# A change to a kernel

A Trainium2 kernel in raw Bass. Each change is traced through the code before it is run; then its result is given, and at the end why.

## The inputs

From the reference program:

~~~python
kernel_name = 'mk_xattn_ffn_d1_seqx_r8_9e0a65'
~~~

The reference program's inputs, by name, type and shape:

~~~text
x: float32 [32, 56, 256]
ctx_1024: float32 [32, 1500, 128]
L0_xattn_Wq: float32 [256, 256]
L0_xattn_bq: float32 [256]
L0_xattn_Wk: float32 [128, 256]
L0_xattn_bk: float32 [256]
L0_xattn_Wv: float32 [128, 256]
L0_xattn_bv: float32 [256]
L0_xattn_Wkv_dca: float32 [128, 512]
L0_xattn_bkv_dca: float32 [512]
L0_xattn_qn_w: float32 [16]
L0_xattn_qn_b: float32 [16]
L0_xattn_kn_w: float32 [16]
L0_xattn_kn_b: float32 [16]
L0_xattn_kn_dca_w: float32 [16]
L0_xattn_kn_dca_b: float32 [16]
L0_xattn_Wo: float32 [256, 256]
L0_xattn_bo: float32 [256]
L0_ffn_Wr: float32 [256, 32]
L0_ffn_Wg: float32 [32, 256, 176]
L0_ffn_Wu: float32 [32, 256, 176]
L0_ffn_Wd: float32 [32, 176, 256]
L0_ffn_Wsg: float32 [256, 704]
L0_ffn_Wsu: float32 [256, 704]
L0_ffn_Wsd: float32 [704, 256]
L0_ffn_Wse: float32 [256, 1]
~~~

## The kernel

This version passes the check below. Parts that the changes do not touch are left out, as marked.

~~~python
from contextlib import ExitStack
import numpy as np
import concourse.bass as bass
from concourse import mybir
F32 = mybir.dt.float32
BF16 = mybir.dt.bfloat16
U32 = mybir.dt.uint32
ALU = mybir.AluOpType
ACT = mybir.ActivationFunctionType
AX = mybir.AxisListType
B, S1, D = 32, 56, 256
SK, DY = 1500, 128
DCA = 16
H, HD = 16, 16
# ... lines 15 to 17 left out
MAIN = SK - DCA
KT = 12
REST = MAIN - (KT - 1) * 128
DROW = 96
DCOL = (KT - 1) * 128 + DROW
KW = DCOL + DCA
KP = KT * 128
VW = 66
PAIRS = H // 2
PR = 2 * S1
SLOT = 1536
E, CAP = 32, 32
F, FH = 176, 88
FS, FC = 704, 6
EPS_ATTN, EPS_LN = 1e-6, 1e-5
SCALE = HD ** -0.5
# ... lines 34 to 40 stand in the diff
    SCORES = KEYS + ("V0", "V1", "M0") + tuple(f"S{j}" for j in range(8))
    DROPPED = [("O1",), (), ("Y",), KEYS, SCORES, SCORES + ("M1", "O0") + tuple(f"E{j}" for j in range(8))]
    @classmethod
    def units(cls, s, kind):
        return [u for u in cls.BODY[s] if u not in cls.DROPPED[kind]]
# ... lines 46 to 50 left out
    def body(cls, unit, b, kind):
        s = 0 if unit in cls.BODY[0] else 1
        n = len(cls.PROLOGUE[s]) + cls.units(s, kind).index(unit)
        if kind == cls.FIRST:
            return s, n
        n += len(cls.units(s, cls.FIRST)) - len(cls.BODY[s])
        if kind == cls.FULL:
            return s, n + len(cls.BODY[s]) * b
        return s, n + len(cls.BODY[s]) * (B - 3) + sum(len(cls.units(s, k)) for k in range(cls.NO_CONTEXT, kind))
# ... lines 60 to 70 left out
        self.sb = lambda name, shape, dt=F32: ctx.enter_context(nc.sbuf_tensor(name, shape, dt))
        self.ctxT = self.sb("ctxT", [128, G, T])
        self.ident = self.sb("ident", [128, 128])
class AttentionShared:
    def __init__(self, env, ctx):
        def sb(name, shape, dt=F32):
            return ctx.enter_context(env.nc.sbuf_tensor(name, shape, dt))
# ... lines 78 to 86 left out
def project_queries(env, sh):
    nc, a = env.nc, env.a
    with ExitStack() as ctx:
        def sb(name, shape, dt=F32):
            return ctx.enter_context(nc.sbuf_tensor("q_" + name, shape, dt))
        def sem(name):
            return ctx.enter_context(nc.semaphore("q_" + name))
# ... lines 94 to 114 left out
        slot = [ctx.enter_context(nc.psum_tensor(f"qslot{i}", [128, SLOT], F32)) for i in range(2)]
# ... lines 116 to 133 left out
        def _(sp):
            sp.dma_start(x[:], a["x"].rearrange("b s d -> (b s) d").rearrange("(n p) d -> p n d", p=128)).then_inc(x_loaded, 16)
            def const(dst, src):
                sp.dma_start(dst, src).then_inc(consts_loaded, 16)
# ... lines 138 to 188 left out
        def _(act):
            act.preload_act_table_set("natural_log_exp_and_others")
            def rstd_start(k, src, dst):
                act.wait_ge(centred, k + 1)
                act.activation(dst, src, ACT.Square).then_inc(squared, 1)
                act.wait_ge(var_done, k + 1)
                act.activation(lnv[k][:], var[k][:], ACT.Ln).then_inc(ln_done, 1)
                act.wait_ge(ln_done, k + 1)
                act.activation(rstd[k][:], lnv[k][:], ACT.Exp, scale=-0.5).then_inc(r0_done, 1)
            rstd_start(0, xn[:], sqx[:])
            for unit in range(3):
                act.wait_ge(full, unit + 1)
                act.activation(xnT[:, unit * SLOT:unit * SLOT + cols(unit)], slot[unit % 2][:, 0:cols(unit)],
                               ACT.Copy).then_inc(free, 1)
# ... lines 203 to 214 left out
        def _(dve):
            step = [0]
            def chain(ins):
                step[0] += 1
                ins.then_inc(chain_done, 1)
                dve.wait_ge(chain_done, step[0])
            def normalise(k, sq, n, eps, values):
                dve.wait_ge(squared, k + 1)
                chain(dve.tensor_reduce(tmp[k][:], sq, AX.X, ALU.add))
                dve.tensor_scalar(var[k][:], tmp[k][:], 1.0 / n, eps, ALU.mult, ALU.add).then_inc(var_done, 1)
# ... lines 225 to 233 left out
            dve.scalar_tensor_tensor(out=xn[:], in0=mean_x[:].unsqueeze(2).broadcast_to([128, NT, D]), scalar=-1.0 / D,
                                     in1=x[:], op0=ALU.mult, op1=ALU.add).then_inc(centred, 1)
# ... lines 236 to 238 left out
            for k, w in enumerate(mats):
                last = dve.tensor_reduce(means[:, k, :], w, AX.X, ALU.add)
            chain(last)
            for k, w in enumerate(mats):
                last = dve.scalar_tensor_tensor(out=w, in0=means[:, k, :].unsqueeze(2).broadcast_to([128, H, HD]),
# ... lines 244 to 252 left out
            for unit in range(3, 6):
                n0, n1 = 6 * (unit - 3), min(6 * (unit - 3) + 6, NT)
                dve.wait_ge(full, unit + 1)
                ins = dve.tensor_tensor(q[:, n0:n1].rearrange("p n h d -> p n (h d)"),
                                        slot[unit % 2][:, 0:(n1 - n0) * D].rearrange("p (n f) -> p n f", f=D),
                                        bq[:].rearrange("p h d -> p (h d)").unsqueeze(1).broadcast_to([128, n1 - n0, D]),
                                        ALU.add)
                ins.then_inc(free, 1)
            dve.wait_ge(free, 6)
            dve.memset(mean_x[:], 0.0).then_inc(centred, 1)
            normalise(1, sqx[:].rearrange("p n (h d) -> p (n h) d", d=HD), HD, EPS_ATTN,
                      q[:].rearrange("p n h d -> p (n h) d"))
            dve.wait_ge(free, 9)
            for i in range(2):
                dve.wait_ge(q_hi_done, i + 1)
                dve.scalar_tensor_tensor(out=q_parts[:, 1, :, i, :], in0=qT[:].rearrange("p g (b q) -> p (g b) q", q=S1),
                                         scalar=pair_row[:, i:i + 1], in1=q_parts[:, 0, :, i, :], op0=ALU.mult,
                                         op1=ALU.subtract).then_inc(q_lo_done, 1)
def attention(env, sh):
    nc, a = env.nc, env.a
    with ExitStack() as ctx:
        def sb(name, shape, dt=F32):
            return ctx.enter_context(nc.sbuf_tensor("a_" + name, shape, dt))
        def sem(name):
            return ctx.enter_context(nc.semaphore("a_" + name))
        ident = env.ident
        wkv, bk, bk_last, ln_cols = sh.wkv, sh.bk, sh.bk_last, sh.ln_cols
        pair_out, fold, sel, v_bias = sh.pair_out, sh.fold, sh.sel, sh.v_bias
        q_pack = [sb(f"q_pack{i}", [128, PAIRS, PR], BF16) for i in range(2)]
        kf = [sb(f"kf{g}", [128, KP]) for g in range(G)]
        k_parts = [sb(f"k_parts{g}", [128, 2, KP], BF16) for g in range(G)]
# ... lines 284 to 291 stand in the diff
        vals = [sb(f"vals{i}", [128, KT, PAIRS, VW], BF16) for i in range(2)]
        vals_dca = [sb(f"vals_dca{i}", [128, PAIRS, VW], BF16) for i in range(2)]
        m_in = [sb(f"m_in{i}", [128, 128]) for i in range(2)]
        m_rows = [sb(f"m_rows{i}", [128, PR], BF16) for i in range(2)]
        pt = [sb(f"pt{i}", [128, KT * PR + 16]) for i in range(4)]
        pt_lo = [sb(f"pt_lo{i}", [128, KT * PR + 16], BF16) for i in range(4)]
# ... lines 298 to 300 left out
        slot = [ctx.enter_context(nc.psum_tensor(f"slot{i}", [128, SLOT], F32)) for i in range(2)]
        acc = ctx.enter_context(nc.psum_tensor("acc", [128, PAIRS, 128], F32))
        slot_full = [sem("slot_full0"), sem("slot_full1")]
        slot_free = [sem("slot_free0"), sem("slot_free1")]
        y_loaded = sem("y_loaded")
        zeroed = sem("zeroed")
        q_loaded = [sem("q_loaded0"), sem("q_loaded1")]
        k_loaded = [[sem(f"k_loaded{i}{g}") for g in range(G)] for i in range(2)]
# ... lines 309 to 314 stand in the diff
        lo_done = sem("lo_done")
        lo_rest_done = sem("lo_rest_done")
        pv_done = [sem("pv_done0"), sem("pv_done1")]
        sq_done = sem("sq_done")
        ss_done = sem("ss_done")
# ... lines 320 to 326 left out
        zeros = [y[:, KT - 1, :], kk[:, KT - 1, :], *(t[:] for t in m_in)]
        zeros += [t[:, KT * PR:] for t in (*pt, *pt_lo)]
        zeros += [t[:, c0:c1] for t in kf for c0, c1 in ((MAIN, DCOL), (KW, KP))]
        zeros += [t[:, KT - 1] for t in vals] + [t[:] for t in vals_dca]
        ones = [t[:, 0:KT - 1, :, 32:33] for t in vals] + [t[0:REST, KT - 1, :, 32:33] for t in vals]
        ones += [t[DROW:DROW + DCA, :, 32:33] for t in vals_dca]
# ... lines 333 to 335 left out
        HALF = KT // 2
# ... lines 337 to 340 left out
        def _(sp):
            def load_y(b):
                sp.dma_start(y[:, 0:KT - 1, :], a["ctx"][b, 0:(KT - 1) * 128, :].rearrange("(p t) d -> p t d", p=128)).then_inc(y_loaded, 16)
                sp.dma_start(y[0:REST, KT - 1, :], a["ctx"][b, (KT - 1) * 128:MAIN, :]).then_inc(y_loaded, 16)
                sp.dma_start(y[DROW:DROW + DCA, KT - 1, :], a["ctx"][b, MAIN:SK, :]).then_inc(y_loaded, 16)
# ... lines 346 to 381 left out
        def _(pe):
            def put(use):
                sl, n = use
                if not (isinstance(n, int) and n == 0):
                    pe.wait_ge(slot_free[sl], n)
                return slot[sl]
            def unit_y(use, n):
                ps = put(use)
# ... lines 390 to 393 left out
            def project(use, u, kv, par):
                ps = put(use)
                w = [wkv[k][:, kv].rearrange("p h d -> p (h d)") for k in range(2)]
                for k in range(HALF):
                    t = HALF * u + k
                    out = ps[:, k * D:(k + 1) * D]
                    if t < KT - 1:
                        m = pe.matmul(out, yT[par][:, t * 128:(t + 1) * 128], w[0], start=True, stop=True)
                    else:
                        pe.matmul(out[0:DROW], yT[par][:, t * 128:t * 128 + DROW], w[0], start=True, stop=True)
                        m = pe.matmul(out[DROW:DROW + DCA], yT[par][:, DCOL:DCOL + DCA], w[1], start=True, stop=True)
                m.then_inc(slot_full[1], 1)
            def unit_k(use, u, par, y_use):
                if u == 0:
                    pe.wait_ge(slot_free[0], y_use[1] + 1)
                project(use, u, 0, par)
            def unit_kt(use, g, n):
                ps = put(use)
                pe.wait_ge(kn_ready, 2 * n + g + 1)
                for t in range(KT):
                    m = pe.transpose(ps[:, t * 128:t * 128 + 128], kk[:, t, g * 128:(g + 1) * 128], ident[:])
                m.then_inc(slot_full[0], 1)
            def unit_s(use, n, j, par):
                ps = put(use)
# ... lines 418 to 421 left out
                for c0 in range(0, KP, 512):
                    m = pe.matmul(ps[0:PR, c0:c0 + 512], q_pack[par][:, j, :], k_pack[par][:, j, c0:c0 + 512], start=True, stop=True)
                m.then_inc(slot_full[1], 1)
            def unit_m(use, n, half):
                ps = put(use)
                pe.wait_ge(m_ready, 2 * n + half + 1)
                pe.transpose(ps[:, 0:PR], m_in[half][0:PR, :], ident[0:PR, 0:PR]).then_inc(slot_full[1], 1)
            def unit_e(use, j, par, m_use):
                ps = put(use)
                if j % 4 == 0:
                    pe.wait_ge(slot_free[1], m_use[1] + 1)
                rows = m_rows[j // 4][:].unsqueeze(1)
                for h in range(3):
                    c0 = 512 * h
                    n = 4 if h < 2 else 3
                    pe.matmul(ps[:, c0:c0 + n * PR].rearrange("p (t q) -> p t q", q=PR), sel[:, j % 4, 0, :],
                              rows.broadcast_to([128, n, PR]), start=True, stop=False, skip_group_check=True)
                    if h == 2:
                        pe.matmul(ps[:, c0 + 3 * PR:c0 + 4 * PR], sel[:, j % 4, 1, :], m_rows[j // 4][:], start=False,
                                  stop=False, skip_group_check=True)
                    for k in range(4):
                        t = 4 * h + k
                        m = pe.matmul(ps[:, c0 + k * PR:c0 + (k + 1) * PR], k_pack[par][:, j, t * 128:(t + 1) * 128],
                                      q_pack[par][:, j, :], start=False, stop=True, skip_group_check=True)
                m.then_inc(slot_full[0], 1)
# ... lines 447 to 452 stand in the diff
                for t in range(KT):
                    for part, w in enumerate((hi, pt_lo[j % 4][:])):
                        pe.matmul(acc[:, j, 0:65], w[:, t * PR:t * PR + 128], vals[par][:, t, j, 0:65],
                                  start=(j % 4 == 0 and t == 0 and part == 0), stop=(t == KT - 1 and part == 1),
                                  skip_group_check=True)
                t = KT - 1
                for part, w in enumerate((hi, pt_lo[j % 4][:])):
                    w = w[:, t * PR:t * PR + 128]
                    pe.matmul(acc[:, j, 66:99], w, vals_dca[par][:, j, 0:33], start=False, stop=False, skip_group_check=True)
                    m = pe.matmul(acc[:, j, 66:98], w, vals_dca[par][:, j, 33:65], start=False, stop=(part == 1), skip_group_check=True)
                if j % 4 == 3:
                    m.then_inc(pv_done[j // 4], 1)
            def unit_o(use, b, g):
                ps = put(use)
                pe.wait_ge(o_sum[g], 2 * b + 2)
                pe.matmul(ps[:, 0:S1], o[0][0:PR, g * 128:(g + 1) * 128], fold[0:PR, :], start=True,
                          stop=True).then_inc(slot_full[0], 1)
            use = Slots.prologue
            pe.wait_ge(zeroed, N_ZEROED)
            unit_y(use("Y"), 0)
            unit_k(use("K0"), 0, 0, use("Y"))
            unit_k(use("K1"), 1, 0, None)
            unit_y(use("Y'"), 1)
            project(use("V0"), 0, 1, 0)
            project(use("V1"), 1, 1, 0)
            unit_kt(use("KT0"), 0, 0)
            unit_kt(use("KT1"), 1, 0)
            unit_k(use("K0'"), 0, 1, use("Y'"))
            unit_k(use("K1'"), 1, 1, None)
            unit_y(use("Y''"), 2)
            unit_kt(use("KT0'"), 0, 1)
            unit_kt(use("KT1'"), 1, 1)
# ... lines 485 to 488 left out
            def batch(b, par, kind=Slots.FULL):
                def use(unit):
                    return Slots.body(unit, b, kind)
                def before(unit):
                    if kind == Slots.FIRST:
                        return Slots.prologue(unit + "''" if unit == "Y" else unit)
                    return Slots.body(unit, b - 1, max(kind - 1, Slots.FULL))
                keys, scores = kind < Slots.NO_KEYS, kind < Slots.LAST
                def next_s(j):
                    if scores:
                        unit_s(use(f"S{j}"), b + 1, j, 1 - par)
                unit_e(use("E0"), 0, par, before("M0"))
# ... lines 501 to 517 stand in the diff
                unit_e(use("E4"), 4, par, use("M1"))
                pv(b, 2, par)
                if scores:
                    project(use("V1"), 1, 1, 1 - par)
                unit_e(use("E5"), 5, par, None)
                pv(b, 3, par)
                next_s(1)
                if kind <= Slots.FULL:
                    unit_y(use("Y"), b + 3)
                next_s(2)
# ... lines 528 to 546 stand in the diff
                batch(2 * i + 1, 1)
                batch(2 * i + 2, 0)
            batch(B - 3, 1, Slots.NO_CONTEXT)
            batch(B - 2, 0, Slots.NO_KEYS)
            batch(B - 1, 1, Slots.LAST)
            pv(B - 1, 7, 1)
            unit_o(Slots.body("O1", B, Slots.AFTER), B - 1, 1)
        @block.scalar
        def _(act):
            act.preload_act_table_set("natural_log_exp_and_others")
            act.wait_ge(zeroed, N_ZEROED)
            def take(use):
                act.wait_ge(slot_full[use[0]], use[1] + 1)
# ... lines 560 to 568 stand in the diff
                act.wait_ge(ln_done, n + 1)
                act.activation(rstd[:], rstd[:], ACT.Exp, scale=-0.5).then_inc(r0_ready, 1)
            def ev_kt(n, g, par, use):
                ps = take(use)
                if not isinstance(n, int) or n >= 1:
                    act.wait_ge(klo_ready, 2 * n + g - 1)
                    act.wait_ge(k_loaded[1 - par][g], packs(n - 1, 1 - par))
                act.activation(kf[g][:, 0:MAIN], ps[:, 0:MAIN], ACT.Identity, scale=ln_cols[:, 2:3], bias=ln_cols[:, 3:4])
                act.activation(kf[g][:, DCOL:KW], ps[:, DCOL:KW], ACT.Identity, scale=ln_cols[:, 4:5],
# ... lines 578 to 592 stand in the diff
                act.activation(pt[j % 4][:, 0:KT * PR].rearrange("p (h c) -> p h c", h=3),
                               ps[:].rearrange("p (h c) -> p h c", h=3)[:, :, 0:4 * PR], ACT.Exp).then_inc(slot_free[0], 1)
            def ev_o(b, g, use):
                dst = env.ctxT[:, g, b * S1:(b + 1) * S1] if isinstance(b, int) else env.ctxT[:, g, bass.ds(b * S1, S1)]
# ... lines 597 to 612 stand in the diff
            ev_kt(1, 1, 1, use("KT1'"))
            def batch(b, par, kind=Slots.FULL):
                def use(unit):
# ... lines 616 to 644 stand in the diff
            batch(0, 0, Slots.FIRST)
            with act.Fori(0, (B - 4) // 2) as i:
                batch(2 * i + 1, 1)
                batch(2 * i + 2, 0)
            batch(B - 3, 1, Slots.NO_CONTEXT)
            batch(B - 2, 0, Slots.NO_KEYS)
            batch(B - 1, 1, Slots.LAST)
            ev_o(B - 1, 1, Slots.body("O1", B, Slots.AFTER))
        @block.gpsimd
        def _(pool):
            def low_keys(n, g):
                pool.wait_ge(khi_ready, 2 * n + g + 1)
                pool.tensor_tensor(k_parts[g][:, 1], kf[g][:], k_parts[g][:, 0], ALU.subtract).then_inc(klo_ready, 1)
            def norm_keys(n, g):
                pool.wait_ge(newton, 3 * n + 3)
                k = kk[:, :, g * 128:(g + 1) * 128].rearrange("p t (h d) -> p t h d", d=HD)
                r = rstd[:].rearrange("p (t h) -> p t h", h=H)[:, :, 8 * g:8 * g + 8]
                pool.tensor_tensor(k, k, r.unsqueeze(3).broadcast_to([128, KT, 8, HD]), ALU.mult).then_inc(kn_ready, 1)
            def low_rest(j, use):
                pool.wait_ge(slot_free[0], use[1] + 1)
                hi = pt[j % 4][:].bitcast(BF16)[:, 1::2]
                c = slice(LO, KT * PR)
                pool.tensor_tensor(pt_lo[j % 4][:, c], pt[j % 4][:, c], hi[:, c], ALU.subtract).then_inc(lo_rest_done, 1)
            def add_parts(b, g):
                c = slice(g * 128, (g + 1) * 128)
                for part in (1, 2):
                    pool.wait_ge(o_chain[g], 5 * b + 5)
# ... lines 672 to 694 stand in the diff
                batch(2 * i + 2, 0)
            batch(B - 3, 1, Slots.NO_CONTEXT)
            batch(B - 2, 0, Slots.NO_KEYS)
            batch(B - 1, 1, Slots.LAST)
            add_parts(B - 1, 1)
        @block.vector
        def _(dve):
# ... lines 702 to 706 left out
            def ev_k(u, use):
                ps = slot[1]
                dve.wait_ge(slot_full[1], use[1] + 1)
                whole = HALF if u == 0 else HALF - 1
                ins = dve.tensor_tensor(kk[:, HALF * u:HALF * u + whole, :],
                                        ps[:, 0:whole * D].rearrange("p (t f) -> p t f", f=D),
                                        bk[:].unsqueeze(1).broadcast_to([128, whole, D]), ALU.add)
                if u == 1:
# ... lines 715 to 738 stand in the diff
            def newton_step(n):
                dve.wait_ge(r0_ready, n + 1)
                dve.wait_ge(var_ready, n + 1)
                dve.tensor_tensor(newt[:], rstd[:], rstd[:], ALU.mult).then_inc(newton, 1)
# ... lines 743 to 746 left out
                dve.scalar_tensor_tensor(out=rstd[:], in0=newt[:], scalar=1.5, in1=rstd[:],
                                         op0=ALU.add, op1=ALU.mult).then_inc(newton, 1)
            def maxima(n, j, use):
                ps, half, jj = slot[1], j // 4, j % 4
                dve.wait_ge(slot_full[1], use[1] + 1)
                dve.tensor_reduce(m_in[half][0:PR, jj:jj + 1], ps[0:PR, 0:MAIN], AX.X, ALU.max, negate=True).then_inc(max_done, 1)
                dve.tensor_reduce(m_in[half][0:PR, 4 + jj:5 + jj], ps[0:PR, DCOL:KW], AX.X, ALU.max, negate=True).then_inc(slot_free[1], 1)
                if jj == 3:
                    dve.wait_ge(slot_free[1], use[1] + 1)
                    dve.tensor_copy(m_in[half][0:PR, 32:40], m_in[half][0:PR, 0:8]).then_inc(m_ready, 1)
            def max_rows(n, half, use):
                ps, rows = slot[1], m_rows[half]
                dve.wait_ge(slot_full[1], use[1] + 1)
                dve.tensor_copy(rows[:], ps[:, 0:PR]).then_inc(m_chain, 1)
                dve.wait_ge(m_chain, 2 * n + half + 1)
                dve.tensor_tensor(rows[32:40], ps[32:40, 0:PR], rows[32:40], ALU.subtract).then_inc(slot_free[1], 1)
            def low(j, use):
                dve.wait_ge(slot_free[0], use[1] + 1)
                hi = pt[j % 4][:].bitcast(BF16)[:, 1::2]
                dve.tensor_tensor(pt_lo[j % 4][:, 0:LO], pt[j % 4][:, 0:LO], hi[:, 0:LO], ALU.subtract).then_inc(lo_done, 1)
            def output(b, g):
                at, pairs = slice(g * 128, (g + 1) * 128), slice(4 * g, 4 * g + 4)
                dve.wait_ge(pv_done[g], b + 1)
                dve.reciprocal(rtotal[g][0:PR], acc[0:PR, pairs, 32:99:66]).then_inc(o_chain[g], 1)
                dve.wait_ge(o_chain[g], 5 * b + 1)
                dve.tensor_tensor(coef[g][0:PR], rtotal[g][0:PR].unsqueeze(3).broadcast_to([PR, 4, 2, 2]),
                                  pair_out[0:PR].unsqueeze(1).unsqueeze(1).broadcast_to([PR, 4, 2, 2]), ALU.mult).then_inc(o_chain[g], 1)
                dve.wait_ge(o_chain[g], 5 * b + 2)
                for part, (c0, k) in enumerate(((0, 0), (33, 0), (66, 1))):
                    dve.tensor_tensor(o[part][0:PR, at].rearrange("p (j i d) -> p j i d", i=2, d=HD),
                                      acc[0:PR, pairs, c0:c0 + 32].rearrange("p j (i d) -> p j i d", d=HD),
                                      coef[g][0:PR, :, k, :].unsqueeze(3).broadcast_to([PR, 4, 2, HD]), ALU.mult).then_inc(o_chain[g], 1)
            use = Slots.prologue
            ev_k(0, use("K0"))
            ev_k(1, use("K1"))
# ... lines 782 to 789 stand in the diff
            sums(1, 0)
            sums(1, 1)
            variances(1)
            newton_step(1)
            for j in range(PAIRS):
                maxima(0, j, use(f"S{j}"))
                if j == 3:
                    max_rows(0, 0, use("M0"))
            def batch(b, par, kind=Slots.FULL):
                def use(unit):
                    return Slots.body(unit, b, kind)
                keys, scores = kind < Slots.NO_KEYS, kind < Slots.LAST
# ... lines 802 to 837 stand in the diff
                low(7, use("E7"))
                for j in (5, 6, 7):
                    next_max(j)
            batch(0, 0, Slots.FIRST)
            with dve.Fori(0, (B - 4) // 2) as i:
                batch(2 * i + 1, 1)
                batch(2 * i + 2, 0)
            batch(B - 3, 1, Slots.NO_CONTEXT)
            batch(B - 2, 0, Slots.NO_KEYS)
            batch(B - 1, 1, Slots.LAST)
            output(B - 1, 1)
def feed_forward(env):
    nc = env.nc
    with ExitStack() as ctx:
        def sb(name, shape, dt=F32):
            return ctx.enter_context(nc.sbuf_tensor(name, shape, dt))
# ... lines 854 to 857 left out
class FfnShared:
# ... lines 859 to 868 left out
    def load(self, sp, a, q, par):
        for c in range(2):
            for k, name in enumerate(("Wg", "Wu")):
                sp.dma_start(self.w_up[par][:, c, :, k * F:(k + 1) * F],
                             a[name][bass.ds(q * 4, 4), c * 128:(c + 1) * 128, :].rearrange("e k f -> k e f")
                             if not isinstance(q, int) else
# ... lines 875 to 882 left out
def shared_expert(env, sh):
    nc, a = env.nc, env.a
    with ExitStack() as ctx:
        def sb(name, shape, dt=F32):
            return ctx.enter_context(nc.sbuf_tensor("s_" + name, shape, dt))
        def sem(name):
            return ctx.enter_context(nc.semaphore("s_" + name))
        x, ident = env.x, env.ident
        sq = env.ctxT[:].rearrange("p g t -> p (g t)").rearrange("p (n d) -> p n d", d=D)
# ... lines 892 to 910 left out
        before = sb("before", [128, 128])
# ... lines 912 to 951 left out
        def _(sp):
# ... lines 953 to 956 left out
            ):
                sp.dma_start(dst, src).then_inc(x_loaded, 16)
# ... lines 959 to 966 left out
            ):
                sp.dma_start(dst, src).then_inc(loaded, 16)
# ... lines 969 to 971 left out
        def _(pool):
            pool.wait_ge(x_loaded, 3 * 16)
            pool.tensor_tensor(x[:], x[:], bo[:].unsqueeze(1).broadcast_to([128, NT, D]), ALU.add).then_inc(bias_added, 1)
            pool.wait_ge(h_ready, 2)
            pool.tensor_tensor(sh.h_lo[:], h[:], sh.h_hi[:], ALU.subtract).then_inc(h_ready, 1)
# ... lines 977 to 1039 left out
        def _(act):
            act.preload_act_table_set("natural_log_exp_and_others")
            act.wait_ge(centred, 1)
            act.activation(sq, h[:], ACT.Square).then_inc(squared, 1)
# ... lines 1044 to 1048 left out
            for k, (src, w) in enumerate(((wide, 2048), (rest, 1536))):
                act.wait_ge(turned, k + 1)
                act.activation(flat[:, 2048 * k:2048 * k + w], src[:, 0:w], ACT.Copy).then_inc(hT_ready, 1)
# ... lines 1052 to 1062 left out
        def _(dve):
            step = [0]
            def chain(ins):
                step[0] += 1
                ins.then_inc(chain_done, 1)
                dve.wait_ge(chain_done, step[0])
            dve.wait_ge(bias_added, 1)
            for k, (src, n0, n1) in enumerate(((wide, 0, 8), (rest, 8, NT))):
                dve.wait_ge(proj_done, k + 1)
                ins = dve.tensor_tensor(x[:, n0:n1], x[:, n0:n1], src[:, 0:(n1 - n0) * D].rearrange("p (n d) -> p n d", d=D), ALU.add)
                ins.then_inc(x1_ready, 1)
            dve.wait_ge(x1_ready, 2)
            chain(dve.tensor_reduce(mean_x[:], x[:], AX.X, ALU.add))
            dve.scalar_tensor_tensor(out=h[:], in0=mean_x[:].unsqueeze(2).broadcast_to([128, NT, D]), scalar=-1.0 / D,
                                     in1=x[:], op0=ALU.mult, op1=ALU.add).then_inc(centred, 1)
            dve.wait_ge(squared, 1)
            chain(dve.tensor_reduce(tmp[:], sq, AX.X, ALU.add))
            dve.tensor_scalar(var[:], tmp[:], 1.0 / D, EPS_LN, ALU.mult, ALU.add).then_inc(var_done, 1)
# ... lines 1081 to 1094 left out
            for n in range(NT):
                ins = dve.max(top[:, n], logits[:, n, 0:E])
            chain(ins)
            for n in range(NT):
                ins = dve.max_index(top_at[:, n], top[:, n], logits[:, n, 0:E])
            chain(ins)
            dve.tensor_copy(top_atf[:], top_at[:, :, 0:4]).then_inc(chain_done, 1)
            dve.tensor_tensor(wtop[:], top[:, :, 0:4], top[:, :, 0:1].broadcast_to([128, NT, 4]), ALU.subtract).then_inc(top_ready, 1)
# ... lines 1103 to 1120 left out
            dve.scalar_tensor_tensor(out=sh.place[:], in0=wide[:, 0:NT * E].rearrange("p (n e) -> p n e", e=E), scalar=1.0,
                                     in1=sel[:], op0=ALU.add, op1=ALU.mult).then_inc(place_ready, 1)
# ... lines 1123 to 1135 left out
            def add_shared(tg):
                for n in range(*GROUPS[tg]):
                    dve.wait_ge(down_done, n + 1)
                    dve.scalar_tensor_tensor(out=x[:, n], in0=wide[:, (n % 4) * 512:(n % 4) * 512 + D], scalar=sig[:, n:n + 1],
                                             in1=x[:, n], op0=ALU.mult, op1=ALU.add).then_inc(added, 1)
# ... lines 1141 to 1146 left out
def routed_experts(env, sh):
    nc, a = env.nc, env.a
    QN = E // 4
    with ExitStack() as ctx:
        def sb(name, shape, dt=F32):
            return ctx.enter_context(nc.sbuf_tensor("r_" + name, shape, dt))
        def sem(name):
            return ctx.enter_context(nc.semaphore("r_" + name))
# ... lines 1155 to 1287 left out
        def _(act):
            act.preload_act_table_set("natural_log_exp_and_others")
            act.wait_ge(gathered, 1)
            for c in range(2):
                for k in range(2):
                    act.activation(xeT[:, c, k * 512:(k + 1) * 512], gather[:, c, k * 512:(k + 1) * 512], ACT.Copy).then_inc(xeT_ready, 1)
            def group(q, par):
# ... lines 1295 to 1297 left out
                act.activation(guT[par][:].rearrange("p k t -> p (k t)"), turn_ps[0:FH, 0:256], ACT.Copy).then_inc(guT_ready, 1)
# ... lines 1299 to 1302 left out
            for n in range(NT):
# ... lines 1304 to 1306 left out
                act.activation(slotsT[n % 2][:].rearrange("p q t -> p (q t)"), st[n % 2], ACT.Copy).then_inc(st_ready, 1)
        @block.vector
        def _(dve):
            step = [0]
            def chain(ins):
                step[0] += 1
                ins.then_inc(chain_done, 1)
# ... lines 1314 to 1325 left out
            def group(q):
                dve.wait_ge(en_done, q + 1)
                dve.tensor_scalar(en[:], en[:], 1.0, None, ALU.add).then_inc(gu_chain, 1)
# ... lines 1329 to 1342 left out
                dve.tensor_tensor(at(ye_lo), ye[:], at(ye_hi), ALU.subtract).then_inc(ye_ready, 1)
# ... lines 1344 to 1347 left out
            for n in range(NT):
                dve.wait_ge(combined, n + 1)
                dve.tensor_tensor(x[:, n], x[:, n], out_ps[n % 2][:, 0:D], ALU.add).then_inc(out_ready, 1)
def kernel(**inputs):
# ... lines 1352 to 1355 left out
    def rows(*names):
# ... lines 1357 to 1394 left out
~~~

## The check

Each version is built for the chip and then run in the instruction-level simulator with its race detector on. The run must end, and the outputs must be finite and agree with the reference within bounds. A version can fail by a data race, a semaphore race, a deadlock, NaN or inf, wrong values, a read of memory that it has not written, or a refusal by the build. The simulator fills memory that was never written with NaN and refuses most reads of bytes that still belong to an earlier tile. The race detector takes semaphore waits and drains, with what follows from them, as order. Queue order serves between TensorE's matmuls and transposes, except in the row-tile case below; on another engine it does not order a compute instruction's write after an earlier compute instruction's read, whatever the distance. It also counts as data races, when nothing orders them, two engines on one PSUM bank and 32-partition quadrant, reads included; two matmuls from different row tiles of one tiling mode into one bank and quadrant; and two Pool instructions in which different Q7 cores both read or both write the same 16 partitions, the cores being counted from each operand's start partition. A wait on an engine's compute instruction covers its earlier compute instructions. Most reads of SBUF or PSUM bytes last written under another tensor's name are refused, padding included.

## Change 1, to the kernel above

~~~diff
--- before.py
+++ after.py
@@ -34,7 +34,7 @@
 class Slots:
     PROLOGUE = [["Y", "Y'", "KT0", "KT1", "Y''", "KT0'", "KT1'"],
                 ["K0", "K1", "V0", "V1", "K0'", "K1'", "S0", "S1", "S2", "S3", "M0", "S4", "S5", "S6", "S7"]]
-    BODY = [["E0", "E1", "E2", "O1", "E3", "E4", "E5", "Y", "E6", "KT0", "O0", "E7", "KT1"],
+    BODY = [["E0", "E1", "E2", "O1", "E3", "E4", "E5", "Y", "E6", "O0", "KT0", "E7", "KT1"],
             ["M1", "K0", "K1", "V0", "S0", "V1", "S1", "S2", "S3", "M0", "S4", "S5", "S6", "S7"]]
     FIRST, FULL, NO_CONTEXT, NO_KEYS, LAST, AFTER = range(6)
     KEYS = ("Y", "K0", "K1", "KT0", "KT1")
@@ -284,8 +284,9 @@
         k_pack = [sb(f"k_pack{i}", [128, PAIRS, KP], BF16) for i in range(2)]
         y = sb("y", [128, KT, DY])
         yT = [sb(f"yT{i}", [128, SLOT]) for i in range(2)]
+        v_raw = sb("v_raw", [128, KT // 2, D])
         kk = sb("kk", [128, KT, D])
-        sq = [sb(f"sq{i}", [128, KT // 2, D]) for i in range(2)]
+        sq = sb("sq", [128, KT // 2, D])
         var = sb("var", [128, KT * H])
         rstd = sb("rstd", [128, KT * H])
         newt = sb("newt", [128, KT * H])
@@ -309,6 +310,8 @@
         khi_ready = sem("khi_ready")
         klo_ready = sem("klo_ready")
         vhi_done = sem("vhi_done")
+        vlo_done = sem("vlo_done")
+        vlo_chain = sem("vlo_chain")
         max_done = sem("max_done")
         m_ready = sem("m_ready")
         m_chain = sem("m_chain")
@@ -447,6 +450,8 @@
             def pv(b, j, par):
                 if j % 4 == 0 and (not isinstance(b, int) or b > 0):
                     pe.wait_ge(o_chain[j // 4], 5 * b)
+                if j == 0:
+                    pe.wait_ge(vlo_done, 2 * b + 2)
                 pe.wait_ge(lo_done, PAIRS * b + j + 1)
                 pe.wait_ge(lo_rest_done, PAIRS * b + j + 1)
                 hi = pt[j % 4][:].bitcast(BF16)[:, 1::2]
@@ -501,17 +506,17 @@
                 if kind != Slots.FIRST:
                     pv(b - 1, 7, 1 - par)
                 unit_m(use("M1"), b, 1)
+                if keys:
+                    unit_k(use("K0"), 0, par, before("Y"))
                 unit_e(use("E1"), 1, par, None)
                 if keys:
-                    unit_k(use("K0"), 0, par, before("Y"))
+                    unit_k(use("K1"), 1, par, None)
                 unit_e(use("E2"), 2, par, None)
                 pv(b, 0, par)
-                if keys:
-                    unit_k(use("K1"), 1, par, None)
+                if scores:
+                    project(use("V0"), 0, 1, 1 - par)
                 if kind != Slots.FIRST:
                     unit_o(use("O1"), b - 1, 1)
-                if scores:
-                    project(use("V0"), 0, 1, 1 - par)
                 unit_e(use("E3"), 3, par, None)
                 pv(b, 1, par)
                 next_s(0)
@@ -528,19 +533,19 @@
                 unit_e(use("E6"), 6, par, None)
                 pv(b, 4, par)
                 next_s(3)
+                unit_o(use("O0"), b, 0)
                 if keys:
                     unit_kt(use("KT0"), 0, b + 2)
-                pv(b, 5, par)
                 if scores:
                     unit_m(use("M0"), b + 1, 0)
-                unit_o(use("O0"), b, 0)
+                pv(b, 5, par)
                 next_s(4)
                 unit_e(use("E7"), 7, par, None)
                 next_s(5)
+                pv(b, 6, par)
                 if keys:
                     unit_kt(use("KT1"), 1, b + 2)
                 next_s(6)
-                pv(b, 6, par)
                 next_s(7)
             batch(0, 0, Slots.FIRST)
             with pe.Fori(0, (B - 4) // 2) as i:
@@ -560,9 +565,11 @@
                 return slot[use[0]]
             def ev_y(use, par):
                 act.activation(yT[par][:], take(use)[:], ACT.Copy).then_inc(slot_free[0], 1)
-            def squares(u, k_use):
+            def squares(n, u, k_use):
                 act.wait_ge(slot_free[1], k_use[1] + 1)
-                act.activation(sq[u][:], kk[:, HALF * u:HALF * (u + 1), :], ACT.Square).then_inc(sq_done, 1)
+                if not isinstance(n, int) or n >= 1 or u == 1:
+                    act.wait_ge(ss_done, 2 * n + u)
+                act.activation(sq[:], kk[:, HALF * u:HALF * (u + 1), :], ACT.Square).then_inc(sq_done, 1)
             def rstd_start(n):
                 act.wait_ge(var_ready, n + 1)
                 act.activation(rstd[:], var[:], ACT.Ln).then_inc(ln_done, 1)
@@ -578,15 +585,24 @@
                                bias=ln_cols[:, 5:6]).then_inc(slot_free[0], 1)
                 act.wait_ge(slot_free[0], use[1] + 1)
                 act.activation(k_parts[g][:, 0], kf[g][:], ACT.Copy).then_inc(khi_ready, 1)
-            def high_vals(u, par, use):
+            def copy_vals(n, u, use):
                 ps = take(use)
+                if not isinstance(n, int) or n >= 1 or u == 1:
+                    act.wait_ge(vlo_done, 2 * n + u)
                 whole = HALF if u == 0 else HALF - 1
-                ins = act.activation(vals[par][:, HALF * u:HALF * u + whole, :, 0:32],
-                                     ps[:, 0:whole * D].rearrange("p (t j c) -> p t j c", t=whole, c=32), ACT.Copy)
+                ins = act.activation(v_raw[:, 0:whole, :], ps[:, 0:whole * D].rearrange("p (t f) -> p t f", f=D), ACT.Copy)
                 if u == 1:
-                    last = ps[:, whole * D:(whole + 1) * D].rearrange("p (j c) -> p j c", c=32)
-                    act.activation(vals[par][0:REST, KT - 1, :, 0:32], last[0:REST], ACT.Copy)
-                    ins = act.activation(vals_dca[par][DROW:DROW + DCA, :, 0:32], last[DROW:DROW + DCA], ACT.Copy)
+                    rows = DROW + DCA
+                    ins = act.activation(v_raw[0:rows, whole, :], ps[0:rows, whole * D:(whole + 1) * D], ACT.Copy)
+                ins.then_inc(slot_free[1], 1)
+            def high_vals(n, u, par, use):
+                act.wait_ge(slot_free[1], use[1] + 1)
+                v = v_raw[:].rearrange("p t (j c) -> p t j c", c=32)
+                whole = HALF if u == 0 else HALF - 1
+                ins = act.activation(vals[par][:, HALF * u:HALF * u + whole, :, 0:32], v[:, 0:whole], ACT.Copy)
+                if u == 1:
+                    act.activation(vals[par][0:REST, KT - 1, :, 0:32], v[0:REST, whole], ACT.Copy)
+                    ins = act.activation(vals_dca[par][DROW:DROW + DCA, :, 0:32], v[DROW:DROW + DCA, whole], ACT.Copy)
                 ins.then_inc(vhi_done, 1)
             def probs(j, use):
                 ps = take(use)
@@ -597,16 +613,17 @@
                 act.activation(dst, take(use)[:, 0:S1], ACT.Identity, bias=v_bias[:, g:g + 1]).then_inc(slot_free[0], 1)
             use = Slots.prologue
             ev_y(use("Y"), 0)
-            squares(0, use("K0"))
-            squares(1, use("K1"))
+            squares(0, 0, use("K0"))
+            squares(0, 1, use("K1"))
             ev_y(use("Y'"), 1)
-            high_vals(0, 0, use("V0"))
-            high_vals(1, 0, use("V1"))
+            for u in range(2):
+                copy_vals(0, u, use(f"V{u}"))
+                high_vals(0, u, 0, use(f"V{u}"))
             rstd_start(0)
             ev_kt(0, 0, 0, use("KT0"))
             ev_kt(0, 1, 0, use("KT1"))
-            squares(0, use("K0'"))
-            squares(1, use("K1'"))
+            squares(1, 0, use("K0'"))
+            squares(1, 1, use("K1'"))
             ev_y(use("Y''"), 0)
             rstd_start(1)
             ev_kt(1, 0, 1, use("KT0'"))
@@ -616,29 +633,33 @@
                     return Slots.body(unit, b, kind)
                 keys, scores = kind < Slots.NO_KEYS, kind < Slots.LAST
                 probs(0, use("E0"))
+                if keys:
+                    squares(b + 2, 0, use("K0"))
                 probs(1, use("E1"))
-                if keys:
-                    squares(0, use("K0"))
                 probs(2, use("E2"))
-                if keys:
-                    squares(1, use("K1"))
+                if scores:
+                    copy_vals(b + 1, 0, use("V0"))
                 if kind != Slots.FIRST:
                     ev_o(b - 1, 1, use("O1"))
-                if scores:
-                    high_vals(0, 1 - par, use("V0"))
                 probs(3, use("E3"))
                 if keys:
-                    rstd_start(b + 2)
+                    squares(b + 2, 1, use("K1"))
+                if scores:
+                    high_vals(b + 1, 0, 1 - par, use("V0"))
                 probs(4, use("E4"))
                 if scores:
-                    high_vals(1, 1 - par, use("V1"))
+                    copy_vals(b + 1, 1, use("V1"))
                 probs(5, use("E5"))
+                if keys:
+                    rstd_start(b + 2)
                 if kind <= Slots.FULL:
                     ev_y(use("Y"), 1 - par)
+                if scores:
+                    high_vals(b + 1, 1, 1 - par, use("V1"))
                 probs(6, use("E6"))
+                ev_o(b, 0, use("O0"))
                 if keys:
                     ev_kt(b + 2, 0, par, use("KT0"))
-                ev_o(b, 0, use("O0"))
                 probs(7, use("E7"))
                 if keys:
                     ev_kt(b + 2, 1, par, use("KT1"))
@@ -672,23 +693,46 @@
                     if part == 2:
                         pool.wait_ge(o_sum[g], 2 * b + 1)
                     pool.tensor_tensor(o[0][0:PR, c], o[0][0:PR, c], o[part][0:PR, c], ALU.add).then_inc(o_sum[g], 1)
+            def low_vals(n, u, par):
+                pool.wait_ge(vhi_done, 2 * n + u + 1)
+                v = v_raw[:].rearrange("p t (j c) -> p t j c", c=32)
+                whole = HALF if u == 0 else HALF - 1
+                dst = vals[par][:, HALF * u:HALF * u + whole]
+                ins = pool.tensor_tensor(dst[:, :, :, 33:65], v[:, 0:whole], dst[:, :, :, 0:32], ALU.subtract)
+                if u == 1:
+                    for k, (dst, rows) in enumerate(((vals[par][:, KT - 1], slice(0, REST)), (vals_dca[par][:], slice(DROW, DROW + DCA)))):
+                        ins.then_inc(vlo_chain, 1)
+                        pool.wait_ge(vlo_chain, 2 * n + k + 1)
+                        ins = pool.tensor_tensor(dst[rows, :, 33:65], v[rows, whole], dst[rows, :, 0:32], ALU.subtract)
+                ins.then_inc(vlo_done, 1)
+                if u == 1:
+                    pool.wait_ge(vlo_done, 2 * n + 2)
+            for u in range(2):
+                low_vals(0, u, 0)
             for n in range(2):
                 for g in range(G):
                     norm_keys(n, g)
                 for g in range(G):
                     low_keys(n, g)
             def batch(b, par, kind=Slots.FULL):
-                keys = kind < Slots.NO_KEYS
+                keys, scores = kind < Slots.NO_KEYS, kind < Slots.LAST
                 for j in range(PAIRS):
                     low_rest(j, Slots.body(f"E{j}", b, kind))
                     if j == 1 and kind != Slots.FIRST:
                         add_parts(b - 1, 1)
+                    if scores and j == 4:
+                        low_vals(b + 1, 0, 1 - par)
+                    if keys and j == 5:
+                        norm_keys(b + 2, 0)
                     if j == 5:
                         add_parts(b, 0)
-                    if keys and j in (3, 4):
-                        norm_keys(b + 2, j - 3)
-                    if keys and j >= 6:
-                        low_keys(b + 2, j - 6)
+                    if keys and j == 6:
+                        norm_keys(b + 2, 1)
+                        low_keys(b + 2, 0)
+                    if keys and j == 7:
+                        low_keys(b + 2, 1)
+                    if scores and j == 7:
+                        low_vals(b + 1, 1, 1 - par)
             batch(0, 0, Slots.FIRST)
             with pool.Fori(0, (B - 4) // 2) as i:
                 batch(2 * i + 1, 1)
@@ -715,24 +759,10 @@
                     rows = DROW + DCA
                     ins = dve.tensor_tensor(kk[0:rows, KT - 1, :], ps[0:rows, whole * D:(whole + 1) * D], bk_last[0:rows], ALU.add)
                 ins.then_inc(slot_free[1], 1)
-            def low_vals(n, u, par):
-                ps = slot[1]
-                dve.wait_ge(vhi_done, 2 * n + u + 1)
-                whole = HALF if u == 0 else HALF - 1
-                v = vals[par][:, HALF * u:HALF * u + whole]
-                ins = dve.tensor_tensor(v[:, :, :, 33:65], ps[:, 0:whole * D].rearrange("p (t j c) -> p t j c", t=whole, c=32),
-                                        v[:, :, :, 0:32], ALU.subtract)
-                if u == 1:
-                    last = ps[:, whole * D:(whole + 1) * D].rearrange("p (j c) -> p j c", c=32)
-                    v = vals[par][0:REST, KT - 1]
-                    dve.tensor_tensor(v[:, :, 33:65], last[0:REST], v[:, :, 0:32], ALU.subtract)
-                    v = vals_dca[par][DROW:DROW + DCA]
-                    ins = dve.tensor_tensor(v[:, :, 33:65], last[DROW:DROW + DCA], v[:, :, 0:32], ALU.subtract)
-                ins.then_inc(slot_free[1], 1)
             def sums(n, u):
                 dve.wait_ge(sq_done, 2 * n + u + 1)
                 dve.tensor_reduce(newt[:, u * HALF * H:(u + 1) * HALF * H],
-                                  sq[u][:].rearrange("p t (h d) -> p (t h) d", d=HD), AX.X, ALU.add).then_inc(ss_done, 1)
+                                  sq[:].rearrange("p t (h d) -> p (t h) d", d=HD), AX.X, ALU.add).then_inc(ss_done, 1)
             def variances(n):
                 dve.wait_ge(ss_done, 2 * n + 2)
                 dve.tensor_scalar(var[:], newt[:], 1.0 / HD, EPS_ATTN, ALU.mult, ALU.add).then_inc(var_ready, 1)
@@ -782,8 +812,6 @@
             sums(0, 0)
             sums(0, 1)
             variances(0)
-            low_vals(0, 0, 0)
-            low_vals(0, 1, 0)
             newton_step(0)
             ev_k(0, use("K0'"))
             ev_k(1, use("K1'"))
@@ -802,36 +830,31 @@
                 def next_max(j):
                     if scores:
                         maxima(b + 1, j, use(f"S{j}"))
+                max_rows(b, 1, use("M1"))
                 low(0, use("E0"))
-                max_rows(b, 1, use("M1"))
+                if keys:
+                    ev_k(0, use("K0"))
                 low(1, use("E1"))
                 if keys:
-                    ev_k(0, use("K0"))
+                    ev_k(1, use("K1"))
+                    sums(b + 2, 0)
                 if kind != Slots.FIRST:
                     output(b - 1, 1)
-                if keys:
-                    ev_k(1, use("K1"))
                 low(2, use("E2"))
-                if keys:
-                    sums(b + 2, 0)
-                if scores:
-                    low_vals(b + 1, 0, 1 - par)
+                next_max(0)
+                low(3, use("E3"))
                 if keys:
                     sums(b + 2, 1)
                     variances(b + 2)
-                low(3, use("E3"))
-                next_max(0)
+                low(4, use("E4"))
+                next_max(1)
                 if keys:
                     newton_step(b + 2)
-                low(4, use("E4"))
-                if scores:
-                    low_vals(b + 1, 1, 1 - par)
+                output(b, 0)
                 low(5, use("E5"))
-                next_max(1)
-                output(b, 0)
                 next_max(2)
+                next_max(3)
                 low(6, use("E6"))
-                next_max(3)
                 if scores:
                     max_rows(b + 1, 0, use("M0"))
                 next_max(4)
~~~

### Trace

1. The hunks, in order.
- BODY: slot 0 order becomes ... E6, O0, KT0, E7, KT1.
- Buffers: new fp32 `v_raw` [128, 6, 256]; `sq` shrinks from two tensors to one.
- Semaphores: new `vlo_done` and `vlo_chain`.
- `pv`: j == 0 waits `vlo_done`.
- PE batch: K0, K1, V0, O1, O0, KT0, M0, pv5, pv6 and KT1 move.
- ACT: `squares` takes n and waits `ss_done`; `copy_vals` moves slot[1] to `v_raw`; `high_vals` reads `v_raw`; the batch is reordered.
- Pool: `low_vals` arrives; `norm_keys` moves.
- DVE: `low_vals` leaves, `sums` reads the single `sq`, the batch is reordered.

2. Space. `v_raw` is 6*256*4 = 6144 bytes per partition, and the dropped `sq` was the same. Net zero. PSUM is untouched: 3 + 3 + 2 banks.

3. Do PE issue orders match BODY? PE now issues E0, pv(b-1,7), M1, K0, E1, K1, E2, pv0, V0, O1, E3, pv1, S0, E4, pv2, V1, E5, pv3, S1, Y, S2, E6, pv4, S3, O0, KT0, M0, pv5, S4, E7, S5, pv6, KT1, S6, S7. Its slot 0 units read E0 E1 E2 O1 E3 E4 E5 Y E6 O0 KT0 E7 KT1, equal to BODY[0]. Its slot 1 units read M1 K0 K1 V0 S0 V1 S1 S2 S3 M0 S4..S7, equal to BODY[1]. ACT takes slot 0 in the same order, with V0 and V1 between. DVE takes M1, K0, K1, then S0, S1, S2, S3, M0, S4..S7. FIRST drops O1, NO_CONTEXT drops Y and NO_KEYS the keys; each kind guards the same units on the engines.

4. `slot_free[1]` is now incremented by ACT too (`copy_vals`), the rest by DVE. Can two increments cross? PE's `put` waits for all earlier frees before filling the slot, and the consumer waits `slot_full[1]`. So DVE's free of S0 follows ACT's free of V0 by way of PE. Each threshold is met by one increment only. The same chain keeps ACT and DVE off each other's PSUM banks in slot[1].

5. `v_raw`, writer and readers. `copy_vals(n, u)` waits `vlo_done` 2n+u: for n = 0, u = 0 none; (0,1) waits 1; (1,0) waits 2; (1,1) waits 3. Pool's `low_vals` increments once per u, after `vhi_done` 2n+u+1. Hence the overwrite follows Pool's read, and ACT's own `high_vals` read through `vhi_done`. `high_vals` reads after `slot_free[1]` reaches use+1, which `copy_vals` posts on its last instruction. Same-engine read after write is covered.

6. Bytes of `v_raw` for u = 1: whole = 5, rows 0:112 of index 5 are copied. Readers use 0:76 (REST = 1484-1408) and 96:112. PE writes rows 0:96 and 96:112 in that column block. No unwritten byte is read.

7. Is `low_vals` legal on Pool? All operands are SBUF, as the Trainium skill requires since GPSIMD cannot touch PSUM. The pattern has three free dims, as `norm_keys` does. The third instruction starts at partition 96, so its cores are counted from there and differ from those of the 128-row instructions. Before it: `vlo_chain` reaches 2n+1, then 2n+2, one increment per preceding instruction. After it: `pool.wait_ge(vlo_done, 2 * n + 2)`. Both sides are fenced.

8. `vals[1-par]` is overwritten by `high_vals(b+1, 0)`, while pv(b-1,7) read it. ACT runs it after probs(3), whose `slot_full[0]` wait is on E3; pv(b-1,7) is issued after E0. Covered. The reader side: removed DVE order between `low_vals` and `low` is replaced by `pe.wait_ge(vlo_done, 2 * b + 2)`; for b = 0 that is 2, the prologue's two.

9. Single `sq`. squares(n,1) waits `ss_done` 2n+1, squares(n+1,0) waits 2n+2, squares(0,1) waits 1. `sums` posts 2n+u+1. Each overwrite follows the read. Does `sums(b+2,0)` overwrite `newt` while newton_step(b+1) reads it? Its `sq_done` comes from an ACT instruction that waited on ev_k K0, a later DVE instruction, which covers the earlier read. `var` is covered likewise by squares following rstd_start on ACT.

10. `kk` and `rstd`. ev_k K0 waits `slot_full[1]` of K0, issued after the last KT1, so the transposes are done. rstd_start(b+2) overwrites `rstd` that norm_keys(b+1,1) read: `kn_ready`, KT1, then ACT's ev_kt of the previous batch order it.

11. `pt` and `pt_lo` reuse: E4..E7 must follow pv0..pv3, and next E0..E3 must follow pv4..pv7. pv0 precedes E3, pv3 precedes S1 and E6; pv5 and pv6 end in their batch; pv7 follows the next E0 and precedes E1. All hold, and pv waits both low parts.

12. Deadlock in the prologue. ACT's squares(0,1) needs sums(0,0); DVE has only ev_k K0, K1 ahead of it. copy_vals(0,1) needs Pool's low_vals(0,0), first on Pool. newton_step(0) needs rstd_start(0), after high_vals(0,1). squares(1,1) needs sums(1,0), after ev_k K1'. No cycle.

13. Deadlock in a middle batch, first half. max_rows M1 needs only E0, pv(b-1,7), M1. K0 needs it freed; low(0) and ev_k K0 follow probs(0); squares(b+2,0) then probs(1). K1 freed after low(1). V0 freed by ACT after probs(2). output(b-1,1) follows sums(b+2,0), whose squares came before probs(1); then add_parts, O1, E3. S0 after pv1; next_max(0) precedes low(3). squares K1 follows probs(3), sums(b+2,1) follows low(3).

14. Second half. copy_vals V1 needs low_vals(b+1,0) after low_rest(4); probs(4) is earlier on ACT. rstd_start needs variances, done before low(4). newton_step needs next_max(1), which needs S1 after E5, pv3. Y, E6 follow. norm_keys(b+2,0) follows newton; then add_parts, O0, KT0. M0 needs next_max(3), after S3. pv5 needs low(5) and low_rest(5), both ahead. E7 needs ev_kt KT0, whose `klo_ready` 2b+3 belongs to the previous batch. pv6 needs low(6); norm_keys(b+2,1) precedes KT1. low_vals(b+1,1) ends Pool's batch and its vhi is already posted. No cycle; the tail only omits units.

15. `acc`: output(b,0) reads the first bank while pv4 onward writes the second; pv(b+1,0) waits `o_chain[0]` 5b+5. `yT[1-par]` is written by ev_y after Y, issued after V1. `m_rows` writes follow M0 and M1, issued after E3 and the prior E7.

16. The SP loop's lines are left out; what it waits on (named slot units, key semaphores) keeps its meaning, since Y keeps its place in BODY[0] and `low_keys` still runs g = 0 before g = 1.

17. Nothing printed breaks order, counts or legality. The riskiest new access is the Pool write at partition 96, closed by the `vlo_chain` and `vlo_done` waits. The remaining doubt lies in unprinted SP lines. The forecast is a pass.

Verdict before the run: it passes the check (chance of passing: 85 in 100).

### Result

The version passed the check.

## Why change 1 passed

A near version failed with a data race:

~~~text
RaceCondition: Serialization hazard (Pool instruction with Q7 core 6 reading SBUF partitions 96-111 then Pool instruction with Q7 core 0 reading SBUF partitions 96-111): the earlier instruction is Pool instruction #7 and engine Pool is only synchronized with Pool instructions through #6 when the current instruction issues; two Q7 cores both reading, or both writing, the same 16 SBUF partitions at the same time can corrupt data and hang the Pool engine (seen on trn2 hardware). Make the Pool engine wait for the earlier instruction's completion before it issues the current one.
Earlier instruction:
[cut]
~~~

From that version to this one (the hunks that bear on the fault; 4 others are left out):

~~~diff
--- before.py
+++ after.py
@@ -312,4 +312,5 @@
         vhi_done = sem("vhi_done")
         vlo_done = sem("vlo_done")
+        vlo_chain = sem("vlo_chain")
         max_done = sem("max_done")
         m_ready = sem("m_ready")
@@ -699,7 +701,11 @@
                 ins = pool.tensor_tensor(dst[:, :, :, 33:65], v[:, 0:whole], dst[:, :, :, 0:32], ALU.subtract)
                 if u == 1:
-                    for dst, rows in ((vals[par][:, KT - 1], slice(0, REST)), (vals_dca[par][:], slice(DROW, DROW + DCA))):
+                    for k, (dst, rows) in enumerate(((vals[par][:, KT - 1], slice(0, REST)), (vals_dca[par][:], slice(DROW, DROW + DCA)))):
+                        ins.then_inc(vlo_chain, 1)
+                        pool.wait_ge(vlo_chain, 2 * n + k + 1)
                         ins = pool.tensor_tensor(dst[rows, :, 33:65], v[rows, whole], dst[rows, :, 0:32], ALU.subtract)
                 ins.then_inc(vlo_done, 1)
+                if u == 1:
+                    pool.wait_ge(vlo_done, 2 * n + 2)
             for u in range(2):
                 low_vals(0, u, 0)
~~~

The place that could most easily break is `low_vals`, moved to Pool. Its u = 1 form issues three subtractions: all 128 partitions, rows 0:76, then `vals_dca` rows 96:112. By the message, Q7 cores are counted from the operand's start partition. The first instruction therefore reads partitions 96-111 of `v_raw` with core 6, and the third, starting at 96, reads them with core 0.

The near version issued these back to back, with one increment at the end, and failed with "Q7 core 6 reading SBUF partitions 96-111 then Pool instruction with Q7 core 0". Pair by names: likely the first and third subtractions of `low_vals(0, 1, 0)`, since the message's code is cut. Pool was synchronized only through #6 when the later one issued.

Here `ins.then_inc(vlo_chain, 1)` and `pool.wait_ge(vlo_chain, 2 * n + k + 1)` stand before the second and third subtraction, so a wait on an instruction's completion covers the earlier ones too. `pool.wait_ge(vlo_done, 2 * n + 2)` keeps the next Pool instruction, a full-height one, from overtaking the start-96 one. The rule comes from the message. The four other hunks between the near version and this one are not printed; they are given as not bearing on the fault.

On a chip. No chip run of this version is shown, and a pass in the simulator leaves that open.

The trace in hindsight. The forecast was right, and step 7 decided it: cores counted from partition 96, fences before and after. Step 8's "ACT runs it after probs(3), whose `slot_full[0]` wait is on E3" holds, and so does step 15's "`m_rows` writes follow M0 and M1, issued after E3 and the prior E7" taken in turn: M0 is issued after KT0, later than E3, and M1 after E0 and `pv(b - 1, 7)`, later than the previous batch's E7. Step 14's "E7 needs ev_kt KT0, whose `klo_ready` 2b+3 belongs to the previous batch" is right: with n = b + 2 and g = 0, 2n + g - 1 is 2b + 3, and the previous batch ends at 2b + 4. Step 16 rested on left-out SP lines; this pass settles that doubt for the simulator.

To carry over. When work moves to Pool, compare start partitions of the Pool instructions that no wait or drain orders, neighbouring or not; where different starts put different cores both reading or both writing the same 16 partitions, check for a completion wait or an explicit drain before and after the odd one.
